# A change to a kernel

A Trainium2 kernel in Tile. Each change is traced through the code before it is run; then its result is given, and at the end why.

## The inputs

The reference program's inputs, by name, type and shape:

~~~text
x: float32 [8, 256, 256]
ctx_1024: float32 [8, 256, 256]
mask_BxS2_bk0: bool [8, 256]
g_xattn: float32 [2]
g_ffn: float32 [2]
L0_xattn_Wq: float32 [256, 256]
L0_xattn_bq: float32 [256]
L0_xattn_Wk: float32 [256, 256]
L0_xattn_bk: float32 [256]
L0_xattn_Wv: float32 [256, 256]
L0_xattn_bv: float32 [256]
L0_xattn_Wp: float32 [256, 256]
L0_xattn_bp: float32 [256]
L0_ffn_router_w: float32 [8, 256]
L0_ffn_router_b: float32 [8]
L0_ffn_W: float32 [8, 256, 512]
L0_ffn_V: float32 [8, 256, 512]
L0_ffn_W_out: float32 [8, 512, 256]
L1_xattn_W_Q: float32 [256, 256]
L1_xattn_b_Q: float32 [256]
L1_xattn_W_K: float32 [256, 256]
L1_xattn_b_K: float32 [256]
L1_xattn_W_V: float32 [256, 256]
L1_xattn_b_V: float32 [256]
L1_xattn_W_O: float32 [256, 256]
L1_xattn_b_O: float32 [256]
L1_ffn_gate_w: float32 [16, 256]
L1_ffn_Wg: float32 [16, 1024, 256]
L1_ffn_Wu: float32 [16, 1024, 256]
L1_ffn_Wd: float32 [16, 256, 1024]
L1_ffn_Sg: float32 [512, 256]
L1_ffn_Su: float32 [512, 256]
L1_ffn_Sd: float32 [256, 512]
~~~

## The kernel

This version passes the check below. Parts that the changes do not touch are left out, as marked.

~~~python
from contextlib import ExitStack, nullcontext
import numpy as np
import concourse.bacc as bacc
import concourse.bass as bass
import concourse.tile as tile
from concourse import mybir
from concourse._compat import with_exitstack
from concourse.bass_utils import run_bass_kernel_spmd
from concourse.masks import make_identity
F32 = mybir.dt.float32
BF16 = mybir.dt.bfloat16
I32 = mybir.dt.int32
# ... lines 13 to 16 left out
PSUM = bass.MemoryType.PSUM
DRAM = bass.MemoryType.DRAM
P = 128
B = 8
S = 256
D = 256
H = 16
HD = 16
N = B * S
NT = N // P
# ... lines 27 to 34 left out
class Net:
    def __init__(self, tc, consts):
# ... lines 37 to 41 left out
        self.ones = consts.tile([P, P], BF16, name="ones")
        nc.gpsimd.memset(self.ones, 1.0)
        self.before = consts.tile([P, P], BF16, name="before")
        nc.gpsimd.affine_select(
            out=self.before, in_=self.ones, pattern=[[1, P]], compare_op=ALU.is_gt, fill=0.0,
            base=0, channel_multiplier=-1,
        )
        self.x = consts.tile([P, NT, D], F32, name="x")
# ... lines 50 to 52 left out
        nc.vector.tensor_scalar(self.cols, count, -float(P), None, ALU.add)
        self.tile_no = consts.tile([P, NT], BF16, name="tile_no")
        nc.vector.tensor_copy(self.tile_no, count[:, 0:NT])
        row = self.x[:, 1, 0:NT].bitcast(I32)
        self.row_no = consts.tile([P, NT], BF16, name="row_no")
        nc.gpsimd.iota(row, pattern=[[0, NT]], base=0, channel_multiplier=1)
        nc.vector.tensor_copy(self.row_no, row)
    def copy(self, out, in_):
        self.flip ^= 1
# ... lines 62 to 76 stand in the diff
        u = pool.tile([P, n], F32, name=f"{name}_u", bufs=bufs)
        nc.vector.tensor_scalar(a, mv[:, :, 1], EPS, None, ALU.add)
# ... lines 79 to 87 stand in the diff
        for k, t in enumerate(pair):
            last = self.nc.vector.tensor_scalar(
                xn[:, k, :], self.x[:, t, :], mv[:, i + k, 0:1], r[:, i + k : i + k + 1],
                ALU.subtract, ALU.mult,
            )
        return last
    def turn(self, xn, psum, tag, out, copy):
        ps = psum.tile([P, 2, 2, P], F32, name="ln_ps", tag=tag)
        for k in range(2):
            for kc in range(2):
                self.nc.tensor.transpose(ps[:, kc, k, :], xn[:, k, kc * P : (kc + 1) * P], self.ident)
        copy(out, ps.rearrange("p k i q -> p k (i q)"))
    def norm_pair(self, stats, i, pair, xn, psum, tag, out, copy):
        last = self.normed(stats, i, pair, xn)
        self.turn(xn, psum, tag, out, copy)
        return last
    def attend(
        self, n, psum, find_maxima, place_maxima, weigh, values_of, normalise, extra, first=0
    ):
        with self.tc.manual_schedule(engines={mybir.EngineType.PE}):
            for s in range(n + 4):
# ... lines 109 to 120 stand in the diff
                    normalise((s - 5) // 2)
    def weighted(self, work, oT, widen, out):
        nc = self.nc
        den = work.tile([P, 16], F32, name="den")
        nc.vector.reciprocal(den, oT.rearrange("p a b d -> p (a b) d")[:, :, HD])
        o = work.tile([P, 8, 2, HD], F32, name="o_in")
        widen.tensor_tensor(
            o.rearrange("p b a d -> p a b d"), oT[:, :, :, 0:HD],
            den.rearrange("p (a b) -> p a b", a=2).unsqueeze(3).to_broadcast([P, 2, 8, HD]), ALU.mult,
        )
        nc.vector.transpose(out, o.rearrange("p b a d -> p (b a d)"))
    def unordered(self, put, group, puts):
        self.tc.declare_no_dep(put.ins, group=group, reason="other rows")
        self.tc.add_to_no_dep_group(group, put.ins)
        self.wait_for(put, puts)
    def wait_for(self, dma, puts):
        for name in puts:
            self.tc.add_manual_dep(
                dma.ins, name,
                mybir.DependencyInfo(mybir.DependencyClass.Sync, mybir.DependencyReason.DATA),
            )
    def prefix(self, psum, mask, n, tag="a", last=True):
        ps = psum.tile([P, NT, n], F32, name="prefix", tag=tag)
        self.nc.tensor.matmul(ps, self.before, mask, start=True, stop=False)
        for t in range(NT - 1):
            left = NT - 1 - t
            self.nc.tensor.matmul(
                ps[:, t + 1 :, :], self.ones, mask[:, t : t + 1, :].to_broadcast([P, left, n]),
                start=False, stop=last and t == NT - 2,
            )
        return ps
def attention0(net, ctxT, w, tanh_g, load_gates, router, kept, ps_s, kv1):
    tc, nc, x = net.tc, net.nc, net.x
    with ExitStack() as es:
        big = es.enter_context(tc.tile_pool(name="a0_big", bufs=1))
        qT = [kept[0], big.tile([P, S * HD], F32, name="qT")]
        kT = [kept[1], big.tile([P, S * HD], F32, name="kT")]
        v = [t.rearrange("p (k j d) -> p k j d", j=4, d=32) for t in kept[2:]]
        gb = big.tile([P, D], F32, name="gb")
# ... lines 160 to 163 left out
        pp = proj.enter_context(
            tc.tile_pool(name="a0_proj", bufs=1, side="right", reuse_waits="tile")
        )
        wq = pp.tile([P, 2, HD // 2, 32], F32, name="wq")
        wk = pp.tile([P, 2, HD // 2, 32], F32, name="wk")
        wv = pp.tile([P, 2, HD // 2, 32], F32, name="wv")
        bias = pp.tile([P, 34], F32, name="bias")
        xnT = pp.tile([P, 2, N], F32, name="xnT")
        def halves(ap):
            return ap.rearrange("p k (j b s) -> p k j b s", b=2, s=S)
        def load_ctx(bb, kc):
            nc.sync.dma_start(
                halves(ctxT)[:, kc, :, bb, :], halves(w["ctxT"])[:, kc, :, bb, :]
            )
        def load_x(bb):
            rows = lambda a: a.rearrange("p (j b t) d -> p j b t d", b=2, t=2)[:, :, bb, :, :]
            for j in range(4):
                nc.sync.dma_start(
                    rows(x)[:, j], rows(w["x"].rearrange("(t p) d -> p t d", p=P))[:, j]
                )
        nc.sync.dma_start(wv, w["wv0"])
        load_ctx(0, 0)
        load_ctx(0, 1)
# ... lines 187 to 197 stand in the diff
        nc.vector.tensor_copy(ident, net.ident)
        later = big.tile([P, P], BF16, name="later")
        causal = pp.tile([P, P], F32, name="causal")
        nc.gpsimd.memset(causal, 0.0)
        nc.gpsimd.affine_select(
            out=causal, in_=causal, pattern=[[-1, P]], compare_op=ALU.is_ge, fill=NEG,
            base=0, channel_multiplier=1,
        )
        nc.vector.tensor_copy(later, causal)
        def project(wt, src, bb, bias, put):
            for c in range(wt.shape[2]):
                ps = ps_s.tile([P, S], F32, name="proj", tag="s")
                for kc in range(2):
                    for j in range(4):
                        b = 2 * j + bb
                        nc.tensor.matmul(
                            ps[32 * j : 32 * j + 32, :], wt[:, kc, c, :],
                            src[:, kc, b * S : (b + 1) * S], start=kc == 0, stop=kc == 1,
                        )
                put(
                    c, ps, lambda out: nc.scalar.activation(
# ... lines 219 to 235 stand in the diff
            dst = kT[bb].rearrange("p (t c two) -> p t c two", c=HD // 2, two=2)
            lates = {}
            def put(c, ps, copy):
                nc.scalar.activation(
                    dst[:, :, c, 0], ps, AF.Identity, bias=bias[:, 16 + c : 17 + c],
                    scale=bias[:, 32:33],
                )
# ... lines 243 to 255 stand in the diff
                )
        def queries(bb):
# ... lines 258 to 264 stand in the diff
            for k0 in range(0, 32, 4):
                ps = ps_s.tile([P, 4, P], F32, name="vtr", tag="s")
                for k in range(4):
                    nc.tensor.transpose(
                        ps[:, k, :], vT[:, (k0 + k) * P : (k0 + k + 1) * P], net.ident
                    )
                net.copy(
# ... lines 272 to 300 stand in the diff
            sc = [ps_s.tile([P, 3, P], F32, name="sc", tag="s") for _ in range(4)]
            for lo, n, q0 in ((0, 1, 0), (1, 2, P)):
                for j in range(4):
                    rows = slice(32 * j, 32 * j + 32)
                    nc.tensor.matmul(
                        sc[j][:, lo : lo + n, :], qT[bb][rows, at + q0 : at + q0 + P],
                        kT[bb][rows, at : at + n * P], start=lo == 0, stop=False,
                    )
            for j in range(4):
                nc.tensor.matmul(
                    sc[j][:, 0:3:2, :], ident, later.unsqueeze(1).to_broadcast([P, 2, P]),
# ... lines 312 to 337 stand in the diff
        one = es.enter_context(
            tc.tile_pool(name="a0_one", bufs=1, side="right", reuse_waits="tile")
        )
        work = es.enter_context(
            tc.tile_pool(name="a0_work", bufs=2, side="right", reuse_waits="tile")
        )
        wp = one.tile([P, HD // 2, D], F32, name="wp")
        nc.sync.dma_start(wp, w["wp0"])
        oT = [one.tile([P, S * HD // 2], F32, name="oT") for bb in range(2)]
        pTs, oAs = {}, {}
        def place_maxima(g, ps):
            m, bb, at = maxima[g % 2], g // 8, 2 * g % H * S
            both = m.rearrange("p b (j d) -> p b j d", d=32)[:, :, :, HD + 1 : HD + 3]
            nc.vector.tensor_tensor(both[:, 1, :, :], both[:, 1, :, :], both[:, 2, :, :], ALU.min)
            for qt in range(2):
                nc.tensor.transpose(ps[:, qt * P : (qt + 1) * P], m[:, qt, :], net.ident)
            q = qT[bb][:, at : at + 2 * S].rearrange("p (u q) -> p u q", u=2)
            both = ps.unsqueeze(1).to_broadcast([P, 2, S])
            nc.vector.tensor_tensor(q, q, both, ALU.add)
        def weigh(u):
            bb, at = u // H, u % H * S
            sc = [ps_s.tile([P, 3, P], F32, name="scT", tag="s") for _ in range(4)]
            for lo, n, k0 in ((0, 2, 0), (2, 1, P)):
                for j in range(4):
                    rows = slice(32 * j, 32 * j + 32)
                    nc.tensor.matmul(
                        sc[j][:, lo : lo + n, :], kT[bb][rows, at + k0 : at + k0 + P],
                        qT[bb][rows, at + k0 : at + S], start=True, stop=True,
                    )
            pTs[u] = []
            for j in range(4):
                p = work.tile([P, 3, P], F32, name="pT", bufs=9)
                nc.scalar.activation(p, sc[j], AF.Exp, scale=SCALE)
# ... lines 371 to 374 left out
                pTs[u].append(p)
        def values_of(u, o_ps):
            bb, h = u // H, u % H
            pT = pTs.pop(u)
            for kt, (lo, hi) in enumerate(((0, 2), (2, 3))):
                for j in range(4):
                    nc.tensor.matmul(
                        o_ps[32 * j : 32 * j + 32, kt * P :], v[bb][:, 2 * h + kt, j, :],
                        pT[j][:, lo:hi, :], start=kt == 0, stop=kt == 1,
                    )
            if u % 2 == 0:
                oAs[u // 2] = work.tile([P, 2, 2, P], F32, name="oA", tag="2k", bufs=5)
            nc.scalar.copy(
                oAs[u // 2][:, :, u % 2, :].rearrange("p i k -> p k i"),
                o_ps.rearrange("p (k i) -> p k i", i=2),
            )
        def normalise(g):
            bb, at = g // 8, 2 * g % H * S // 2
            oA = oAs.pop(g)
            turned = work.tile([P, 2, 8, 32], F32, name="o_turned", tag="2k", bufs=5)
# ... lines 395 to 397 left out
            net.weighted(work, turned, nc.vector, oT[bb][:, at : at + S])
        def project_out(k):
            bb, tt = divmod(k, 2)
            oT3 = oT[bb].rearrange("p (t c) -> p t c", c=HD // 2)
            ys = [ps_s.tile([P, D], F32, name="y", tag="s") for _ in range(4)]
            for c in range(HD // 2):
                for j in range(4):
                    rows = slice(32 * j, 32 * j + 32)
                    nc.tensor.matmul(
                        ys[j], oT3[rows, tt * P : (tt + 1) * P, c], wp[rows, c, :],
                        start=c == 0, stop=c == HD // 2 - 1,
                    )
            for j in range(4):
                t = 4 * j + k
                if k == 3 or j < 2:
                    nc.vector.scalar_tensor_tensor(
                        x[:, t, :], ys[j], tanh_g, x[:, t, :], ALU.mult, ALU.add
                    )
                else:
                    y = work.tile([P, D], F32, name="y_sb")
                    nc.scalar.activation(y, ys[j], AF.Identity, scale=tanh_g)
                    nc.gpsimd.tensor_tensor(x[:, t, :], x[:, t, :], y, ALU.add)
            router.keep_x(k)
# ... lines 421 to 441 stand in the diff
            2 * H, ps_s, find_maxima, place_maxima, weigh, values_of, normalise, extra, first=2
        )
        with tc.manual_schedule(engines={mybir.EngineType.PE}):
            kv1.fill("vv")
            router.choose(slice(0, 3))
            project_out(3)
            stats[3] = net.norm_stats(work, range(3, NT, 4), 2)
# ... lines 449 to 452 left out
            for args in waiting:
# ... lines 454 to 456 left out
class Router:
    def __init__(self, net, w, consts, dram, tanh_g):
        self.net, self.tanh_g, nc = net, tanh_g, net.nc
# ... lines 460 to 466 left out
        shape = [P, NT, E0]
        self.lg = consts.tile(shape, F32, name="lg")
        self.top = [consts.tile(shape, BF16, name=f"top{k}") for k in range(2)]
        self.sel = consts.tile(shape, BF16, name="sel")
        self.best = [consts.tile([P, NT], F32, name=f"best{k}") for k in range(2)]
        self.wgt = consts.tile(shape, F32, name="wgt")
        nc.gpsimd.memset(self.wgt, 0.0)
        self.key = consts.tile(shape, BF16, name="key")
        self.rest = consts.tile(shape, F32, name="rest")
        self.first = consts.tile([P, NT], BF16, name="first")
# ... lines 477 to 484 left out
        self.tok = consts.tile([P, NT, 2], BF16, name="tok")
        nc.vector.tensor_copy(self.tok[:, :, 0], net.tile_no)
        nc.vector.tensor_scalar(self.tok[:, :, 1], net.row_no, 1.0, None, ALU.add)
    def load(self):
        nc = self.net.nc
        for dst, src in self.loads:
            nc.sync.dma_start(dst, src)
# ... lines 492 to 499 left out
        self.puts = [put.ins.name]
    def keep_x(self, k):
        put = self.net.nc.sync.dma_start(self.sum_rows[:, k:NT:4, :], self.net.x[:, k:NT:4, :])
        self.puts.append(put.ins.name)
    def take_x(self):
        for b in range(B):
# ... lines 506 to 508 left out
    def norm(self, stats, i, pair, pool, psum, tag):
        xn = pool.tile([P, 2, D], F32, name="r_xn", tag="2k", bufs=5)
        xnT = pool.tile([P, 2, 2 * P], F32, name="r_xnT", tag="2k", bufs=5)
        self.net.norm_pair(stats, i, pair, xn, psum, tag, xnT, self.net.nc.scalar.copy)
        both = slice(pair[0], pair[1] + 1, pair[1] - pair[0])
        self.net.nc.sync.dma_start(self.rows[:, both, 0:D], xn)
        return both, xnT, psum, tag
    def logits(self, both, xnT, psum, tag):
        nc = self.net.nc
        ps = psum.tile([P, 2, E0], F32, name="lg_ps", tag=tag)
# ... lines 519 to 527 left out
    def choose(self, quarters):
# ... lines 529 to 533 left out
        shape = part(self.lg).shape
# ... lines 535 to 561 left out
    def place(self, one, work, kv1, psum):
        net, nc = self.net, self.net.nc
        self.work, self.found = work, None
        shape = [P, NT, E0]
        R0 = CAP0 // P
        with net.tc.manual_schedule(engines={mybir.EngineType.PE}):
# ... lines 568 to 573 left out
            slot = one.tile(shape, I32, name="slot")
# ... lines 575 to 599 left out
        net, work, nc = self.net, self.work, self.net.nc
# ... lines 601 to 607 left out
        ps = psum.tile([P, R0, 2], F32, name="idp", tag=tag)
# ... lines 609 to 615 left out
        self.found = nc.vector.scalar_tensor_tensor(
            ids, idf[:, :, 0], float(P), idf[:, :, 1], ALU.mult, ALU.add
        )
# ... lines 619 to 628 left out
    def add(self, e, ids, ys):
# ... lines 630 to 639 left out
class Kv1:
    def __init__(self, net, ctxT, w, kT, v, pool, psum, dram):
        self.net, self.ctxT, self.kT, self.v, self.psum, self.tag = net, ctxT, kT, v, psum, "s"
# ... lines 643 to 647 left out
        self.mask = pool.tile([P, 512], F32, name="mask32")
# ... lines 649 to 657 left out
        for dst, src in self.loads:
# ... lines 659 to 669 left out
        ps = self.psum.tile([P, 512], F32, name="kproj", tag=self.tag)
# ... lines 671 to 681 left out
    def values(self, t):
        nc = self.net.nc
        ps = self.psum.tile([P, D], F32, name="vproj", tag=self.tag)
        for kc in range(2):
            nc.tensor.matmul(
                ps, self.ctxT[:, kc, t * P : (t + 1) * P], self.wv[:, kc, :],
                start=kc == 0, stop=kc == 1,
            )
        nc.scalar.copy(
            self.v[t // 8][:, t % 8, :, 0:HD], ps.rearrange("p (h d) -> p h d", d=HD)
        )
def ffn0(net, w, router, work, nexts, kv1, meanwhile):
    tc, nc = net.tc, net.nc
    with ExitStack() as es:
        pool = lambda name: es.enter_context(
            tc.tile_pool(name=name, bufs=2, space=PSUM, reuse_waits="tile")
        )
        ps_a, ps_h, ps_y = pool("f0_ps_a"), pool("f0_ps_h"), pool("f0_ps_y")
        for e in range(E0):
# ... lines 701 to 728 left out
            for r in range(CAP0 // P):
# ... lines 730 to 735 left out
                y = work.tile([P, D], F32, name="y", bufs=4)
                weighed = nc.vector.tensor_scalar(
                    y, ps, rows[:, r, D + e : D + e + 1], router.tanh_g, ALU.mult, ALU.mult
                )
                ys.append(y)
            router.add(e, ids, ys)
            if e + 2 < E0:
                nexts.append(router.find_tokens(e + 2, ps_a, "a"))
            if e < 2:
                with tc.issue_after(weighed.ins):
                    meanwhile(ps_a, "a")
        kv1.psum, kv1.tag = ps_a, "a"
        with tc.issue_after(product.ins):
            kv1.fill("k" * 16 + "v" * NT)
def biases1(net, w, tanh_g, one, psum, tag):
# ... lines 751 to 753 left out
    gb = one.tile([P, D], F32, name="gb1")
    nc.sync.dma_start(bq, w["bq1"])
    nc.sync.dma_start(wo, w["wo1"])
    nc.sync.dma_start(gb, w["bo1"].partition_broadcast(P))
# ... lines 758 to 764 left out
    nc.sync.dma_start(mask8, w["mask"].rearrange("a b -> (a b)").partition_broadcast(P))
    nc.sync.dma_start(which, w["which"])
    some = one.tile([P, B], F32, name="some")
    scale = one.tile([P, 2, B], F32, name="q_scale")
    keep = one.tile([P, 2, B], F32, name="some_rows")
    bqs = one.tile([P, B, 2, 2], F32, name="bqs")
    nc.vector.tensor_reduce(some, mask8.rearrange("p (b k) -> p b k", b=B), AX.X, ALU.min)
    nc.vector.tensor_scalar(some, some, -1.0, 1.0, ALU.mult, ALU.add)
    bq2 = bq.rearrange("p (i two) -> p i two", two=2)
    for k in range(2):
        nc.vector.tensor_scalar(scale[:, k, :], some, which[:, k : k + 1], None, ALU.mult)
        nc.vector.tensor_scalar(keep[:, k, :], some, which[:, 2 + k : 3 + k], None, ALU.max)
        nc.vector.tensor_tensor(
            bqs[:, :, :, k], bq2[:, :, k].unsqueeze(1).to_broadcast([P, B, 2]),
            keep[:, k, :].unsqueeze(2).to_broadcast([P, B, 2]), ALU.mult,
        )
    ps = psum.tile([P, D], F32, name="gb_ps", tag=tag)
    for kc in range(2):
        nc.tensor.matmul(ps, wide[:, kc, :], wo[:, kc, :], start=kc == 0, stop=kc == 1)
    nc.vector.tensor_tensor(gb, gb, ps, ALU.add)
    nc.vector.tensor_scalar(gb, gb, tanh_g, None, ALU.mult)
    yield wo, gb, scale, bqs
def attention1(net, w, tanh_g, kT, v, biases, router, last, ps_s):
    tc, nc, x = net.tc, net.nc, net.x
    with ExitStack() as es:
        pool = lambda name, bufs, **kw: es.enter_context(
            tc.tile_pool(name=name, bufs=bufs, reuse_waits="tile", **kw)
        )
        one = pool("a1_one", 1)
        work = pool("a1_work", 2)
        wq = one.tile([P, 2, 2, P], F32, name="wq1")
        nc.sync.dma_start(wq, w["wq1"])
        wo, gb, scale, bqs = biases
        maxima = [one.tile([P, 2, P], F32, name=f"maxima{i}") for i in range(2)]
# ... lines 799 to 805 stand in the diff
            for i, b in enumerate(batches):
                stats[b] = found, 2 * i
        def normalise_x(b):
            t = 2 * b
            found, i = stats.pop(b)
            xnTs[b] = work.tile([P, 2, S], F32, name="xnT1")
            last = net.norm_pair(
                found, i, (t, t + 1), work.tile([P, 2, D], F32, name="xn1"), ps_s,
                "s", xnTs[b], nc.scalar.copy,
            )
            for k in range(2):
                nc.gpsimd.tensor_tensor(x[:, t + k, :], x[:, t + k, :], gb, ALU.add)
            return last
        def project(b, i):
            if i == 0:
                qTs[b] = work.tile([P, 4, S], F32, name="qT1")
            ps = ps_s.tile([P, S], F32, name="qproj", tag="s")
            for kc in range(2):
                nc.tensor.matmul(
                    ps, wq[:, kc, i, :], xnTs[b][:, kc, :], start=kc == 0, stop=kc == 1
                )
            late = work.tile([P, S], F32, name="q_late")
            for k, out in enumerate((qTs[b][:, 2 * i, :], late)):
                nc.scalar.activation(
                    out, ps, AF.Identity, bias=bqs[:, b, i, k : k + 1],
                    scale=scale[:, k, b : b + 1],
                )
            nc.vector.stream_shuffle(
                qTs[b][:, 2 * i + 1, :], late, list(range(16, 32)) + [0] + [1] * 15
            )
        def find_maxima(u):
            b, ch = divmod(u, 4)
            q, k = qTs[b], kT[ch // 2][:, ch % 2, b * S : (b + 1) * S]
            m = maxima[u // 2 % 2]
            sc = [ps_s.tile([P, 2, S], F32, name="sc1", tag="s") for _ in range(4)]
            for qt in range(2):
                for r in range(4):
                    rows = slice(32 * r, 32 * r + 32)
                    nc.tensor.matmul(
                        sc[r][:, qt, :], q[rows, ch, qt * P : (qt + 1) * P],
                        k[rows, :], start=True, stop=True,
                    )
            for r in range(4):
# ... lines 849 to 857 stand in the diff
                        project(0, 1)
                elif ch == 1:
                    normalise_x(b + 1)
                else:
                    project(b + 1, ch - 2)
        def place_maxima(g, ps):
            m = maxima[g % 2]
            for qt in range(2):
                nc.tensor.transpose(ps[:, qt * P : (qt + 1) * P], m[:, qt, :], net.ident)
            q = qTs[g // 2][:, 2 * g % 4 : 2 * g % 4 + 2, :]
            both = ps.unsqueeze(1).to_broadcast([P, 2, S])
            nc.vector.tensor_tensor(q, q, both, ALU.add)
        def weigh(u):
            b, ch = divmod(u, 4)
            q, k = qTs[b], kT[ch // 2][:, ch % 2, b * S : (b + 1) * S]
            sc = [ps_s.tile([P, 2, S], F32, name="scT1", tag="s") for _ in range(4)]
# ... lines 874 to 881 left out
            for r in range(4):
                p = work.tile([P, 2, S], F32, name="pT1", bufs=11)
                nc.scalar.activation(p, sc[r], AF.Exp, scale=SCALE)
                pTs[u].append(p)
        def values_of(u, o_ps):
            b, ch = u // 4, u % 4
            pT = pTs.pop(u)
            for kt in range(2):
                for r in range(4):
                    nc.tensor.matmul(
                        o_ps[32 * r : 32 * r + 32, :], v[b // 4][:, 2 * b % 8 + kt, 4 * ch + r, :],
                        pT[r][:, kt, :], start=kt == 0, stop=kt == 1,
                    )
            if u % 2 == 0:
                oAs[u // 2] = work.tile([P, 2, S], F32, name="oA1", bufs=2)
            nc.scalar.copy(oAs[u // 2][:, u % 2, :], o_ps)
        def normalise(g):
            b, i = divmod(g, 2)
            oA = oAs.pop(g)
# ... lines 901 to 904 left out
            oTs[b, i] = work.tile([P, S], F32, name="oT1", bufs=4)
            net.weighted(work, turned, nc.gpsimd, oTs[b, i])
        def project_out(b):
            y = ps_s.tile([P, 2, D], F32, name="y1", tag="s")
# ... lines 909 to 914 left out
            nc.vector.scalar_tensor_tensor(
                x[:, 2 * b : 2 * b + 2, :], y, tanh_g, x[:, 2 * b : 2 * b + 2, :],
                ALU.mult, ALU.add,
            )
        router.take_x()
        with tc.manual_schedule(engines={mybir.EngineType.PE}):
            find_stats((0,))
# ... lines 922 to 951 stand in the diff
            last.score((B - 2, B - 1), ps_s)
            last.fill(3)
class Last:
    def __init__(self, net, w, dram, one, few, xnT, tanh_g, out):
        self.net, self.w, self.one, self.few = net, w, one, few
        self.tanh_g, self.out = tanh_g, out
        nc = net.nc
# ... lines 959 to 967 left out
        self.scores = one.tile([P, NT, E1], F32, name="scores")
        self.table = dram.tile([N, ROW], F32, name="table")
        diff = few.tile([P, P], I32, name="diff", bufs=1)
        self.same = one.tile([P, P], BF16, name="same")
        nc.gpsimd.iota(diff, pattern=[[1, P]], base=P, channel_multiplier=-1)
        nc.vector.tensor_scalar(diff, diff, E1 - 1, None, ALU.bitwise_and)
        nc.vector.tensor_scalar(self.same, diff, 0.0, None, ALU.is_equal)
        self.ident = one.tile([P, P], BF16, name="ident1")
        nc.vector.tensor_copy(self.ident, net.ident)
# ... lines 977 to 985 stand in the diff
            self.st[0], 2 * (b - self.st[1]), (2 * b, 2 * b + 1), self.rows[b][:, :, 0:D], psum, "s",
            self.xnT[:, :, b * S : (b + 1) * S], self.net.nc.scalar.copy,
        )
        if self.shared is None:
            self.shared = self.share(psum)
    def score(self, batches, psum):
        nc, few = self.net.nc, self.few
        t0, n = 2 * batches[0], 2 * len(batches)
        shape = [P, n, E1]
        lg = psum.tile(shape, F32, name="lg1", tag="s")
        for i in range(n):
            t = t0 + i
            for kc in range(2):
                nc.tensor.matmul(
                    lg[:, i, :], self.xnT[:, kc, t * P : (t + 1) * P], self.wg[:, kc, :],
                    start=kc == 0, stop=kc == 1,
                )
        s = self.scores[:, t0 : t0 + n, :]
        top = few.tile([P, n], F32, name="top1")
        nc.vector.tensor_reduce(top, lg, AX.X, ALU.max)
        nc.vector.tensor_tensor(s, lg, top.unsqueeze(2).to_broadcast(shape), ALU.subtract)
        nc.scalar.activation(s, s, AF.Exp)
        nc.vector.tensor_reduce(top, s, AX.X, ALU.add)
        nc.vector.reciprocal(top, top)
        nc.vector.tensor_tensor(s, s, top.unsqueeze(2).to_broadcast(shape), ALU.mult)
        table = self.table.rearrange("(t p) c -> p t c", p=P)
        for i, b in enumerate(batches):
            rows = self.rows.pop(b)
            nc.gpsimd.tensor_copy(rows[:, :, D:ROW], s[:, 2 * i : 2 * i + 2, :])
            nc.sync.dma_start(table[:, 2 * b : 2 * b + 2, :], rows)
    def share(self, psum):
        nc, few, x = self.net.nc, self.few, self.net.x
        out = self.out.rearrange("(t p) d -> p t d", p=P)
        for blk in range(N // 512):
            hT = few.tile([P, FS // P, 512], F32, name="shT")
            for f in range(FS // P):
                g = psum.tile([P, 512], F32, name="sg_ps", tag="s")
                u = psum.tile([P, 512], F32, name="su_ps", tag="s")
                for dst, wt in ((g, self.sg), (u, self.su)):
                    for kc in range(2):
                        nc.tensor.matmul(
                            dst, wt[:, kc, f * P : (f + 1) * P],
# ... lines 1028 to 1030 left out
                        if kc == 1 and dst is u:
                            act = few.tile([P, 512], F32, name="sact")
# ... lines 1033 to 1035 left out
            for i in range(4):
                t = 4 * blk + i
                y = psum.tile([P, D], F32, name="sy", tag="s")
                for f in range(FS // P):
# ... lines 1040 to 1043 left out
                    if f == 3:
                        o = few.tile([P, D], F32, name="so", bufs=4)
                        nc.vector.scalar_tensor_tensor(
                            o, y, self.tanh_g, x[:, t, :], ALU.mult, ALU.add
                        )
                        put = nc.sync.dma_start(out[:, t, :], o)
                        self.puts.append(put.ins.name)
                    if f % 2:
                        yield
    def fill(self, n):
        for _ in range(n):
            next(self.shared, None)
    def choose(self, one, psum):
        self.list = one
        with self.net.tc.manual_schedule(engines={mybir.EngineType.PE}):
# ... lines 1059 to 1062 left out
            self.nexts.append(self.find_tokens(1, psum, "s"))
            self.fill(96)
    def find_places(self, one, psum):
        net, few, same = self.net, self.few, self.same
        nc = net.nc
        sT = one.tile([P, 2, P], F32, name="sT")
        ps = psum.tile([P, 2, P], F32, name="sT_ps", tag="s")
# ... lines 1070 to 1103 left out
        above = few.tile([P, 1], F32, name="above")
# ... lines 1105 to 1109 left out
        ps = psum.tile([P, 2, 2, P], F32, name="m_ps", tag="s")
# ... lines 1111 to 1114 left out
        ps = ps.rearrange("p k h (t e) -> p k (h t) e", e=E1)
# ... lines 1116 to 1119 left out
        ps = net.prefix(psum, sel.rearrange("p t k e -> p t (k e)"), 2 * E1, "s", last=False)
# ... lines 1121 to 1130 left out
        shape = [P, NT, E1]
        at = one.tile(shape, F32, name="at1")
# ... lines 1133 to 1147 left out
    def find_tokens(self, e, psum, tag):
        net, few = self.net, self.list
# ... lines 1150 to 1155 left out
        ps = psum.tile([P, 2, 2], F32, name="idp1", tag=tag)
# ... lines 1157 to 1173 left out
    def experts(self):
        net, w, out = self.net, self.w, self.out
        tc, nc = net.tc, net.nc
        with ExitStack() as es:
            pool = lambda name, **kw: es.enter_context(
                tc.tile_pool(name=name, bufs=2, reuse_waits="tile", **kw)
# ... lines 1180 to 1238 left out
def network(ctx, tc, w, out):
    nc = tc.nc
    consts = ctx.enter_context(tc.tile_pool(name="consts", bufs=1))
    dram = ctx.enter_context(tc.tile_pool(name="dram", bufs=1, space=DRAM))
    net = Net(tc, consts)
    tanh_g = consts.tile([P, 2, 2], F32, name="tanh_g")
# ... lines 1245 to 1249 left out
    values = ExitStack()
    with ExitStack() as right, ExitStack() as left:
        pool = lambda es, name, bufs=1, **kw: es.enter_context(
            tc.tile_pool(name=name, bufs=bufs, reuse_waits="tile", **kw)
# ... lines 1254 to 1260 left out
        with ExitStack() as psum:
            ps_s = pool(psum, "a0_ps_s", 8, space=PSUM)
# ... lines 1263 to 1273 left out
    one, few = pool(ctx, "f1_one", side="right"), pool(ctx, "f1_few", 2, side="right")
    last = Last(net, w, dram, one, few, k1[0], tanh_g[:, 1, 1:2], out)
    with ExitStack() as psum:
        ps_s = pool(psum, "a1_ps_s", 8, space=PSUM)
# ... lines 1278 to 1362 left out
~~~

## The check

Each version is built for the chip and then run in the instruction-level simulator with its race detector on. The run must end, and the outputs must be finite and agree with the reference within bounds. A version can fail by a data race, a semaphore race, a deadlock, NaN or inf, wrong values, a read of memory that it has not written, or a refusal by the build. The simulator fills memory that was never written with NaN and refuses most reads of bytes that still belong to an earlier tile. Tile gives a tile its slot at its first write; tiles of one tag take their slots in the order in which the code first writes them, while other ready work may be reordered; a deadlock over slots is found when the kernel is built. The race detector takes semaphore waits and drains, with what follows from them, as order. Queue order serves between TensorE's matmuls and transposes, except in the row-tile case below; on another engine it does not order a compute instruction's write after an earlier compute instruction's read, whatever the distance. It also counts as data races, when nothing orders them, two engines on one PSUM bank and 32-partition quadrant, reads included; two matmuls from different row tiles of one tiling mode into one bank and quadrant; and two Pool instructions in which different Q7 cores both read or both write the same 16 partitions, the cores being counted from each operand's start partition. A wait on an engine's compute instruction covers its earlier compute instructions. Most reads of SBUF or PSUM bytes last written under another tensor's name are refused, padding included.

## Change 1, to the kernel above

~~~diff
--- before.py
+++ after.py
@@ -62,15 +62,19 @@
         if self.flip:
             self.nc.scalar.copy(out, in_)
         else:
-            self.nc.vector.tensor_copy(out, in_)
-    def norm_stats(self, pool, tiles, bufs, name="ln"):
-        nc, x = self.nc, self.x
-        n = len(tiles)
-        mv = pool.tile([P, n, 2], F32, name=f"{name}_mv", bufs=bufs)
-        for i, t in enumerate(tiles):
+            self.copied = self.nc.vector.tensor_copy(out, in_)
+    def norm_stats(self, pool, tiles, bufs, name="ln", steps=None):
+        mv = pool.tile([P, len(tiles), 2], F32, name=f"{name}_mv", bufs=bufs)
+        self.moments(pool, mv, 0, tiles)
+        return self.inverse(pool, mv, bufs, name, steps)
+    def moments(self, pool, mv, i, tiles):
+        for k, t in enumerate(tiles):
             st = pool.tile([P, 6], F32, name="ln_st", bufs=3)
-            nc.vector.bn_stats(st, x[:, t, :])
-            nc.vector.bn_aggr(mv[:, i, :], st)
+            self.nc.vector.bn_stats(st, self.x[:, t, :])
+            self.nc.vector.bn_aggr(mv[:, i + k, :], st)
+    def inverse(self, pool, mv, bufs, name="ln", steps=None):
+        nc = self.nc
+        n = mv.shape[1]
         a = pool.tile([P, n], F32, name=f"{name}_a", bufs=bufs)
         h = pool.tile([P, n], I32, name=f"{name}_h", bufs=bufs)
         r = pool.tile([P, n], F32, name=f"{name}_r", bufs=bufs)
@@ -79,9 +83,15 @@
         nc.vector.tensor_scalar(h, a.bitcast(I32), 1, None, ALU.logical_shift_right)
         nc.vector.tensor_scalar(r.bitcast(I32), h, -1.0, float(0x5F3759DF), ALU.mult, ALU.add)
         for _ in range(3):
-            nc.vector.scalar_tensor_tensor(u, r, -0.5, r, ALU.mult, ALU.mult)
-            nc.vector.tensor_tensor(u, u, a, ALU.mult)
-            nc.vector.scalar_tensor_tensor(r, u, 1.5, r, ALU.add, ALU.mult)
+            if steps is None:
+                nc.vector.scalar_tensor_tensor(u, r, -0.5, r, ALU.mult, ALU.mult)
+                nc.vector.tensor_tensor(u, u, a, ALU.mult)
+                nc.vector.scalar_tensor_tensor(r, u, 1.5, r, ALU.add, ALU.mult)
+            else:
+                steps.tensor_tensor(u, r, r, ALU.mult)
+                steps.tensor_tensor(u, u, a, ALU.mult)
+                steps.tensor_scalar(u, u, -0.5, 1.5, ALU.mult, ALU.add)
+                steps.tensor_tensor(r, r, u, ALU.mult)
         return mv, r
     def normed(self, stats, i, pair, xn):
         mv, r = stats
@@ -109,12 +119,10 @@
                 if first <= s < n:
                     find_maxima(s)
                 extra(s)
-                if s >= 2:
-                    ps = psum.tile([P, 2, S], F32, name="o_ps", tag="s")
                 if 0 <= s - 4 < n:
-                    values_of(s - 4, ps[:, 0, :])
+                    values_of(s - 4, psum.tile([P, S], F32, name="o_ps", tag="s"))
                 if s % 2 == 0 and 0 <= s - 2 < n:
-                    place_maxima(s // 2 - 1, ps[:, 1, :])
+                    place_maxima(s // 2 - 1, psum.tile([P, S], F32, name="mtr", tag="s"))
                 if 0 <= s - 3 < n:
                     weigh(s - 3)
                 if s % 2 == 1 and 0 <= s - 5 < n:
@@ -187,11 +195,11 @@
         nc.sync.dma_start(bias, w["b0"])
         nc.sync.dma_start(wk, w["wk0"])
         load_x(0)
+        load_ctx(1, 0)
+        load_ctx(1, 1)
         load_gates()
         nc.sync.dma_start(gb, w["bp0"].partition_broadcast(P))
         nc.sync.dma_start(wq, w["wq0"])
-        load_ctx(1, 0)
-        load_ctx(1, 1)
         load_x(1)
         router.load()
         ident = big.tile([P, P], BF16, name="ident16")
@@ -219,17 +227,19 @@
                         out, ps, AF.Identity, bias=bias[:, c : c + 1]
                     ),
                 )
-        shuffles = []
-        def shuffle(out, in_, mask):
-            shuffles.append(nc.vector.stream_shuffle(out, in_, mask).ins)
+        moves, evicted = [], []
+        def move(n=2):
+            for _ in range(n):
+                last = nc.vector.stream_shuffle(*moves.pop(0))
+            return last
         def project_pairs(wt, src, bb, bias, dst):
             dst = dst.rearrange("p (t c two) -> p t c two", c=HD // 2, two=2)
             def put(c, ps, copy):
-                copy(dst[:, :, c, 0])
+                evicted.append(copy(dst[:, :, c, 0]).ins)
                 if c % 4 == 3:
                     four = dst[:, :, c - 3 : c + 1, :]
-                    shuffle(
-                        four[:, :, :, 1], four[:, :, :, 0], [16 + i % 16 for i in range(32)]
+                    moves.append(
+                        (four[:, :, :, 1], four[:, :, :, 0], [16 + i % 16 for i in range(32)])
                     )
             project(wt, src, bb, bias, put)
         def keys(bb):
@@ -243,13 +253,23 @@
                 if c % 4 == 0:
                     lates[c // 4] = pp.tile([P, S, 4], F32, name="k_late", bufs=2)
                 late = lates[c // 4]
-                nc.vector.tensor_scalar(
-                    late[:, :, c % 4], ps, bias[:, 33:34], bias[:, 24 + c : 25 + c],
-                    ALU.mult, ALU.add,
-                )
+                if c < 4:
+                    nc.vector.tensor_scalar(
+                        late[:, :, c % 4], ps, bias[:, 33:34], bias[:, 24 + c : 25 + c],
+                        ALU.mult, ALU.add,
+                    )
+                else:
+                    copy = nc.scalar.activation(
+                        late[:, :, c % 4], ps, AF.Identity, bias=bias[:, 24 + c : 25 + c],
+                        scale=bias[:, 33:34],
+                    )
+                    evicted.append(copy.ins)
                 if c % 4 == 3:
-                    shuffle(dst[:, :, c - 3 : c + 1, 1], late, list(range(16, 32)) + [0] * 16)
+                    moves.append(
+                        (dst[:, :, c - 3 : c + 1, 1], late, list(range(16, 32)) + [0] * 16)
+                    )
             project(wk, ctxT, bb, bias[:, 16:32], put)
+        def ones(bb):
             for i in range(2):
                 nc.sync.dma_start(
                     kT[bb][HD + 1 + i : P : 32, :], w["parity"][i : i + 1, :].partition_broadcast(4)
@@ -258,7 +278,7 @@
             project_pairs(wq, xnT, bb, bias[:, 8:16], qT[bb])
         vTs = {}
         def values(bb):
-            vTs[bb] = pp.tile([P, S * HD], F32, name="vT")
+            vTs[bb] = pp.tile([P, S * HD], F32, name="vT") if bb == 0 else qT[1]
             project_pairs(wv, ctxT, bb, bias[:, 0:8], vTs[bb])
         def turn_values(bb):
             vT = vTs[bb]
@@ -272,29 +292,41 @@
                     v[bb][:, k0 : k0 + 4, :, :].rearrange("p k j d -> p k (j d)"), ps
                 )
             nc.gpsimd.memset(v[bb][:, :, :, HD : HD + 1], 1.0)
-        def norm(bb):
+        def norm(bb, moved):
             tiles = [4 * j + 2 * bb + i for j in range(4) for i in range(2)]
-            with tc.issue_after(shuffles[-2 if bb == 0 else -1]):
-                mv, r = net.norm_stats(pp, tiles, 1)
+            with tc.issue_after(moved.ins):
+                mv, r = net.norm_stats(pp, tiles, 1, steps=nc.gpsimd)
                 less = pp.tile([P, 8], F32, name="less")
-                nc.vector.scalar_tensor_tensor(less, mv[:, :, 0], -1.0, r, ALU.mult, ALU.mult)
-                if bb == 0:
-                    nc.vector.tensor_scalar(gb, gb, tanh_g, None, ALU.mult)
+                nc.gpsimd.tensor_tensor(less, mv[:, :, 0], r, ALU.mult)
+                nc.gpsimd.tensor_scalar(less, less, -1.0, None, ALU.mult)
+            if bb == 0:
+                nc.gpsimd.tensor_scalar(gb, gb, tanh_g, None, ALU.mult)
+            return tiles, mv, r, less
+        def normalise_x(tiles, mv, r, less):
             pairs = []
             for i in range(0, 8, 2):
                 xn = pp.tile([P, 2, D], F32, name="xn", bufs=4)
                 for k in range(2):
-                    nc.scalar.activation(
-                        xn[:, k, :], x[:, tiles[i + k], :], AF.Identity,
-                        bias=less[:, i + k : i + k + 1], scale=r[:, i + k : i + k + 1],
-                    )
+                    if i % 4 == 0:
+                        with tc.issue_after(evicted[-1]):
+                            nc.scalar.activation(
+                                xn[:, k, :], x[:, tiles[i + k], :], AF.Identity,
+                                bias=less[:, i + k : i + k + 1], scale=r[:, i + k : i + k + 1],
+                            )
+                    else:
+                        last = nc.gpsimd.tensor_scalar(
+                            xn[:, k, :], x[:, tiles[i + k], :], mv[:, i + k, 0:1],
+                            r[:, i + k : i + k + 1], ALU.subtract, ALU.mult,
+                        )
                 pairs.append((tiles[i], xn))
-            for t in tiles:
-                nc.gpsimd.tensor_tensor(x[:, t, :], x[:, t, :], gb, ALU.add)
+            with tc.issue_after(last.ins):
+                for t in tiles:
+                    nc.gpsimd.tensor_tensor(x[:, t, :], x[:, t, :], gb, ALU.add)
             return pairs
         def turn_norm(pairs):
             for t, xn in pairs:
                 net.turn(xn, ps_s, "s", xnT[:, :, t * P : (t + 2) * P], net.copy)
+        found = []
         def find_maxima(u):
             bb, at = u // H, u % H * S
             m = maxima[u // 2 % 2]
@@ -312,26 +344,37 @@
                     start=False, stop=True,
                 )
             for j in range(4):
-                nc.vector.tensor_reduce(
+                last = nc.vector.tensor_reduce(
                     m[:, :, 32 * j + HD + 1 + u % 2], sc[j], AX.X, ALU.max, negate=True
                 )
+            found.append(last.ins)
         with tc.manual_schedule(engines={mybir.EngineType.PE}):
             ps = ps_s.tile([P, 4, P], F32, name="idle", tag="s")
             for k in range(24):
                 nc.tensor.transpose(ps[:, k % 4, :], net.ident, net.ident)
             values(0)
-            pairs = norm(0)
+            moved = move()
             keys(0)
+            stats = norm(0, moved)
+            values(1)
+            pairs = normalise_x(*stats)
             turn_values(0)
             turn_norm(pairs)
-            pairs = norm(1)
+            with tc.issue_after(net.copied.ins):
+                moved = move(4)
+            ones(0)
             queries(0)
-            values(1)
+            stats = norm(1, moved)
+            move()
             keys(1)
+            pairs = normalise_x(*stats)
             turn_values(1)
             turn_norm(pairs)
             find_maxima(0)
             find_maxima(1)
+            with tc.issue_after(found[-1]):
+                move()
+            ones(1)
             queries(1)
         kv1.load()
         proj.close()
@@ -421,21 +464,28 @@
         def norm_tiles(k, half):
             i, t = 2 * half, 8 * half + k
             waiting.append(router.norm(stats[k], i, (t, t + 4), work, ps_s, "s"))
-        waiting, stats = [], {}
+        waiting, stats, mvs = [], {}, {}
         def extra(s):
             if s % 8 == 5 and s > 8:
                 project_out(s // 8 - 1)
             k, i = divmod(s - 14, 8)
             if 0 <= k < 3:
                 if i == 0:
-                    stats[k] = net.norm_stats(work, range(k, NT, 4), 2)
-                elif i == 2:
+                    mvs[k] = work.tile([P, 4, 2], F32, name="r_mv")
+                if i < 2:
+                    net.moments(work, mvs[k], 2 * i, (k + 8 * i, k + 8 * i + 4))
+                if i == 1:
+                    stats[k] = net.inverse(work, mvs.pop(k), 2, steps=nc.gpsimd)
+                elif i == 3:
                     norm_tiles(k, 0)
-                elif i == 3:
+                elif i == 4:
                     router.logits(*waiting.pop())
                     norm_tiles(k, 1)
-                elif i == 4:
+                elif i == 5:
                     router.logits(*waiting.pop())
+            if s in (4, 6):
+                with tc.issue_after(found[-1]):
+                    move(1)
             if s > 2 * H:
                 kv1.fill("v")
         net.attend(
@@ -799,7 +849,7 @@
         for m in maxima:
             nc.gpsimd.memset(m, 0.0)
         qTs, pTs, oAs, oTs = {}, {}, {}, {}
-        stats, xnTs = {}, {}
+        stats, mvs, xnTs = {}, {}, {}
         def find_stats(batches):
             tiles = range(2 * batches[0], 2 * batches[-1] + 2)
             found = net.norm_stats(work, tiles, 1, f"ln{batches[0]}")
@@ -849,9 +899,19 @@
                 found = nc.vector.tensor_reduce(
                     m[:, :, 32 * r + HD + 1 + u % 2], sc[r], AX.X, ALU.max, negate=True
                 )
-            if u == 5:
+            pair, i = divmod(u - 4, 8)
+            batches = range(2 * pair + 3, min(2 * pair + 5, B))
+            if batches and u > 3 and i < 3:
                 with tc.issue_after(found.ins):
-                    find_stats(range(4, B))
+                    if i == 0:
+                        mvs[pair] = work.tile([P, 2 * len(batches), 2], F32, name="x_mv")
+                    if i < len(batches):
+                        t = 2 * batches[i]
+                        net.moments(work, mvs[pair], 2 * i, (t, t + 1))
+                    if i == 2:
+                        found = net.inverse(work, mvs.pop(pair), 2, "x_ln", nc.gpsimd)
+                        for k, other in enumerate(batches):
+                            stats[other] = found, 2 * k
             if b + 1 < B:
                 if ch == 0:
                     if b == 0:
@@ -922,30 +982,26 @@
             first = normalise_x(0)
             project(0, 0)
             with tc.issue_after(first.ins):
-                find_stats((1, 2, 3))
+                find_stats((1, 2))
         def extra(s):
             b, i = divmod(s - 9, 4)
             if b >= 0:
                 if i == 0:
+                    if b > 0 and b % 2 == 0:
+                        last.score((b - 2, b - 1), ps_s)
                     project_out(b)
-                    if b == B - 2:
-                        last.stats((b,))
-                    elif b % 2:
-                        last.stats((b - 1, b))
-                elif i == 2 and b == B - 2:
+                    last.moments(b)
+                elif i == 2 and (b % 2 or b == B - 2):
+                    last.norm(b - b % 2, ps_s)
+                elif i == 3 and b % 2:
                     last.norm(b, ps_s)
-                elif i > 0 and b % 2:
-                    if i < 3:
-                        last.norm(b - 2 + i, ps_s)
-                    else:
-                        last.score((b - 1, b), ps_s)
             if s > 4 * B + 2:
                 last.fill(3)
         net.attend(4 * B, ps_s, find_maxima, place_maxima, weigh, values_of, normalise, extra)
         with tc.manual_schedule(engines={mybir.EngineType.PE}):
             last.fill(6)
             project_out(B - 1)
-            last.stats((B - 1,))
+            last.moments(B - 1)
             last.fill(6)
             last.norm(B - 1, ps_s)
             last.fill(2)
@@ -977,9 +1033,16 @@
         self.rows = {}
         self.shared = None
         self.puts = []
-    def stats(self, batches):
-        tiles = range(2 * batches[0], 2 * batches[-1] + 2)
-        self.st = self.net.norm_stats(self.few, tiles, 2), batches[0]
+    def moments(self, b):
+        net, few = self.net, self.few
+        alone = b >= B - 2
+        first = b if alone else b - b % 2
+        if b == first:
+            self.mv = few.tile([P, 2 if alone else 4, 2], F32, name="y_mv")
+        net.moments(few, self.mv, 2 * (b - first), (2 * b, 2 * b + 1))
+        if alone or b % 2:
+            steps = net.nc.gpsimd if b < B - 1 else None
+            self.st = net.inverse(few, self.mv, 2, steps=steps), first
     def norm(self, b, psum):
         self.rows[b] = self.few.tile([P, 2, ROW], F32, name="xn3")
         self.net.norm_pair(
~~~

### Trace

1. The hunks, in the diff's order:
   - `copy` records `self.copied`. `norm_stats` splits into `moments` (tags `ln_st`, and `mv` from the caller) and `inverse` (tags `_a`, `_h`, `_r`, `_u`).
   - Newton steps may run on `steps`, which is GpSimd.
   - `attend` takes two PSUM tiles of tag "s", `o_ps` and `mtr`, instead of halves of one bank.
   - The `load_ctx(1, …)` DMAs move earlier.
   - Shuffles are queued in `moves`. `evicted` collects ACT instructions. Keys' `late` for c >= 4 goes to ACT. `ones(bb)` is split off.
   - `vTs[1]` becomes `qT[1]`.
   - `norm` is split from `normalise_x`. Half of the `xn` tiles, `less` and the `gb` scaling go to Pool.
   - `found` is added and the prologue is reordered.
   - attention0 `extra` gets `mvs`, tag `r_mv`, and norms one trip later, plus `move(1)` at s = 4 and 6.
   - attention1 gets `mvs`, tags `x_mv` and `x_ln_*`, in pairs of batches.
   - `Last.stats` becomes `moments` with tag `y_mv`, and score and norm shift.

2. Newton algebra. The old step is u = -0.5·r·r, u *= a, r = (u+1.5)·r. The new one is `u = r*r`, `u*a`, `u*-0.5+1.5`, `r*u`: the same value. The integer shift and magic constant stay on `nc.vector`. The Pool operands `u`, `r`, `a` are F32 SBUF tiles from partition 0, so no PSUM operand reaches Pool and each Q7 core stays on its own 16 partitions. Each Pool step depends on the previous through `u` or `r`, a tracked dependency.

3. `attend` PSUM. `o_ps` is [P, 256] F32, 1 KiB, in its own bank; `mtr` likewise. `values_of` indexes `o_ps[32 * j : 32 * j + 32, kt * P :]`, and `place_maxima` uses `ps[:, qt * P : (qt + 1) * P]` and `ps.unsqueeze(1)`; both fit [P, S]. The old layout had both in one bank; now the ACT copy of one and the DVE add of the other touch different banks. The four `j` matmuls share row extent K = 128 and differ in output quadrant, so no row-tile conflict arises.
   - Could eight slots jam? At an even trip such as s = 16: 4 `sc`, then `o_ps`, `mtr`, 4 `scT`. Each is evicted by an instruction needing only earlier PE work: `exp` needs `pT` slots (9), and `values_of(12)` has already read that unit's four before `weigh(13)`. Every wait points backwards.

4. Is the `moves` list consumed consistently? wt.shape[2] = 8, so each projection pushes 2.
   - `values(0)`: 2, `move()` leaves 0.
   - `keys(0)`, `values(1)`: 4, `move(4)` leaves 0.
   - `queries(0)`: 2, `move()` leaves 0.
   - `keys(1)`: 2, held over `find_maxima(0)`, `(1)`, then `move()` leaves 0.
   - `queries(1)`: 2, taken at s = 4 and s = 6.
   
   No pop of an empty list. `turn_values(0)` comes after v0's moves; `turn_values(1)` after v1's. `find_maxima(0)` reads `qT[0]`, `kT[0]`, whose moves are traced. The first read of `qT[1]` is `find_maxima(16)` at s = 16, after s = 6. `kT[1]` is first read there too.

5. `ones(bb)` against the shuffles. The shuffle writes rows 16 to 31 of odd columns, and the parity DMA must land last on rows 17 and 18 of each quadrant. `ones(0)` follows `move(4)`, which holds keys(0)'s; `ones(1)` follows the `move()` of keys(1). Both write-after-write orders are in trace order, and `ones(0)` precedes `find_maxima(0)`.

6. `vTs[1] = qT[1]`: shapes are both [P, S*HD]. Could queries(1) overwrite values still to be read? `turn_values(1)` transposes come before `queries(1)` in the manual PE order, and the ACT write into `qT[1]` gets a tracked wait on them. queries(1) rewrites even columns by ACT and odd by the two moves, all partitions, so nothing of v remains. The tensor name stays `qT`.

7. `late` tiles, `bufs=2`. keys(0) takes both; they are read by the moves after turn_norm(0). keys(1) takes them again, traced after those moves. The queued moves hold `late` from pool `pp`; keys(1)'s are emitted before `proj.close()`, and those left for s = 4 and 6 touch only `qT[1]`, in `big`. ACT computes scale·ps + bias, the same as mult then add. Within one `late` tile the writers are all DVE (c < 4) or all ACT. DVE and ACT both read `ps` for c < 4, one bank, and Tile serializes same-bank pairs.

8. `norm` and `normalise_x`. `less` = -(mean·r) and ACT gives r·x + less; Pool gives (x - mean)·r. `mv`, `r`, `less` have one buffer: norm(1) is traced after normalise_x(0), and the release has all its readers. `last` is set at i = 2 and 6, before `issue_after(last.ins)`.
   - Is there a cycle through `evicted[-1]`? For bb = 0 it is values(1)'s last eviction, needing ctxT only; for bb = 1 it is keys(1)'s c = 7, needing `late` slots freed by moves behind `net.copied` of turn_norm(0). Both are earlier work. The four `xn` slots are reused after turn_norm(0). `net.copied` exists: turn_values(0) makes eight alternating copies. The lambda returns its activation, so `.ins` is valid.

9. attention0 `extra`. k, i = divmod(s-14, 8). s = 14: tiles (0, 4) at mv 0, 1; s = 15: (8, 12) at 2, 3, then `inverse`; s = 17, 18 norms, 18, 19 logits. For k = 2, i = 5 is s = 35, the last trip of range(36). The indices match `norm_tiles`' i = 2·half. `project_out(k)` runs at s = 13, 21, 29, before each first moment.
   - Tag "2k", 5 slots: at s = 17 live are `oA[6]`, `r_xn`, `r_xnT`, `o_turned`: 4. At s = 18 logits reads the old `r_xnT` first, then the new pair and `oA[7]`. No excess.

10. attention1. u = 4, 5, 6 serve batches 3, 4; u = 12 to 14 serve 5, 6; u = 20 to 22 serve 7 (length 1, so `i < len(batches)` skips u = 21). At u = 28 range(9, 8) is empty. Uses: `normalise_x(b+1)` at u = 4b+1, so batch 3 at 9, 4 at 13, 5 at 17, 6 at 21, 7 at 25, each after its `inverse`; 1 and 2 (u = 1, 5) come from `find_stats((1, 2))`. `x_mv` of pair 1 opens at u = 12 while pair 0 lives to 13: two slots. The loop variable `other` spares `b`; `k` is rebound only after the matmuls.

11. `Last`. b, i = divmod(s-9, 4), last (6, 2) at s = 35. moments(0), (1) make st with first 0; norm(0), norm(1) at b = 1, i = 2, 3; score((0, 1)) at b = 2, i = 0. `xn3`, two slots in `few`, is refilled at b = 3. score((4, 5)) is at b = 6, i = 0; moments(6) is alone, norm(6) at i = 2; then moments(7), norm(7), score((6, 7)). `self.st[1]` is right each time. `project_out(b)` precedes `last.moments(b)`.

12. Space: added tags are tens of bytes per partition (`r_mv` 2·32, `x_ln_*` against the removed `ln4_*`), so no sum is needed. The `gb` scaling on Pool precedes its readers by dependency. Where `maxima` and `kept` are made is left out, and nothing there is altered.

13. Weighing: the riskiest new access is `qT[1]` serving as v's turned source and then the queries, with its last shuffles deferred to s = 4 and 6. The transposes of `turn_values(1)` are traced before `queries(1)`, and `find_maxima` first touches `qT[1]` at s = 16. No fault was found; the remaining doubt is unseen builder limits on Pool forms or slots. The forecast is a pass.

Verdict before the run: it passes the check (chance of passing: 83 in 100).

### Result

The version passed the check. It also gave the right result on a Trainium2 chip.

## Why change 1 passed

A near version deadlocked:

~~~text
DeadlockException: Deadlock detected!
Tile vT_456 (needed by I-466, InstActivation from kernel.py::226) is waiting for a slot of tag 'vT' (without tag= or offset=, a tile's tag is its name) of pool 'a0_proj' (bufs=1); all of that tag's slots are held by vT_213.
Tile vtr_537 (needed by I-538, InstMatmult from kernel.py::286) is waiting for a slot of tag 's' of pool 'a0_ps_s' (bufs=8); all of that tag's slots are held by proj_457, proj_467, proj_477, proj_487, proj_497, proj_507, proj_517, proj_527.
If the tiles on a line above must be live at the same time, raise bufs= for their tag or give some of them another tag.
  line 1407, in kernel: with tile.TileContext(nc) as tc:
~~~

From that version to this one (the hunks that bear on the fault; 9 others are left out):

~~~diff
--- before.py
+++ after.py
@@ -277,5 +279,5 @@
         vTs = {}
         def values(bb):
-            vTs[bb] = pp.tile([P, S * HD], F32, name="vT") if bb == 0 else pp.tile([P, S * HD], F32, name="vT")
+            vTs[bb] = pp.tile([P, S * HD], F32, name="vT") if bb == 0 else qT[1]
             project_pairs(wv, ctxT, bb, bias[:, 0:8], vTs[bb])
         def turn_values(bb):
@@ -348,18 +356,24 @@
             moved = move()
             keys(0)
-            pairs = norm(0, moved)
+            stats = norm(0, moved)
             values(1)
+            pairs = normalise_x(*stats)
             turn_values(0)
             turn_norm(pairs)
-            moved = move(4)
+            with tc.issue_after(net.copied.ins):
+                moved = move(4)
+            ones(0)
             queries(0)
-            pairs = norm(1, moved)
+            stats = norm(1, moved)
             move()
             keys(1)
+            pairs = normalise_x(*stats)
             turn_values(1)
             turn_norm(pairs)
             find_maxima(0)
             find_maxima(1)
-            move()
+            with tc.issue_after(found[-1]):
+                move()
+            ones(1)
             queries(1)
         kv1.load()
~~~

It could most easily have broken where `values(1)` comes before `turn_values(0)` in the manual PE order. The eight projections of `values(1)` are made before vT of `values(0)` is transposed. The line that keeps this right is `vTs[bb] = pp.tile(...) if bb == 0 else qT[1]`: the evictions write a tile of `a0_big` that has a tag of its own there and is not used before that, so its slot is free at this first write and each of the eight `proj` banks is released.

The near version took a second `vT` from `a0_proj` (bufs=1). By its message, the ACT eviction I-466 waits for the slot that vT_213 holds. All eight "s" slots stay held by proj_457 to proj_527, the eight tiles of `values(1)`. The first transpose, `vtr_537`, needs one of them. Only those transposes let vT_213 go, so the cycle closes. The rule comes from the message and the builder: a slot is freed only after its tile's last use, and PE keeps the written order.

The old kernel also asked for a second `vT`, but its `values(1)` stood after `turn_values(0)`, which protected it. The reuse is also safe on the far side: `turn_values(1)` reads `qT[1]` before `queries(1)` rewrites it.

The trace in hindsight. The forecast was right, but the trace only partly closed the risk. Step 6 settled the overwrite of `qT[1]`; no step asked what the moved `values(1)` needs while vT_213 is live and all eight banks are taken.

Step 4, "The first read of `qT[1]` is `find_maxima(16)`": `turn_values(1)` and the shuffles of `values(1)` read it earlier. Step 13's "first touches" holds only for `find_maxima`.

Step 5, "writes rows 16 to 31 of odd columns": for keys the mask has 32 entries, so all 32 rows of each quadrant are written.

Step 8, "needing ctxT only": the evictions also need `wv`, `bias`, PSUM slots and a destination, the last being what deadlocked nearby.

The run settles step 13's doubt about Pool forms and slots.

To carry over. When a projection is moved ahead of the transposes that free its predecessor's single-buffered tile, count the PSUM tiles it fills before them against the pool's slots, and check that its evictions write to a destination that does not wait for those transposes.
